# A change to a kernel

A Trainium2 kernel in raw Bass. Each change is traced through the code before it is run; then its result is given, and at the end why.

## The inputs

From the reference program:

~~~python
kernel_name = 'mk_decoder_postln_d1_seqx_r4_c090d8'
~~~

The reference program's inputs, by name, type and shape:

~~~text
x: float32 [4, 512, 512]
ctx_2048: float32 [4, 64, 512]
L0_attn_Wq: float32 [512, 512]
L0_attn_Wk: float32 [512, 512]
L0_attn_Wv: float32 [512, 512]
L0_attn_Wo: float32 [512, 512]
L0_xattn_ln_w: float32 [512]
L0_xattn_ln_b: float32 [512]
L0_xattn_wq: float32 [2048, 512]
L0_xattn_wq_scale: float32 []
L0_xattn_q_in_scale: float32 [512]
L0_xattn_wqx: float32 [2048, 512]
L0_xattn_wqx_scale: float32 []
L0_xattn_qx_in_scale: float32 [512]
L0_xattn_wk: float32 [1024, 512]
L0_xattn_wk_scale: float32 []
L0_xattn_k_in_scale: float32 [512]
L0_xattn_wv: float32 [1024, 512]
L0_xattn_wv_scale: float32 []
L0_xattn_v_in_scale: float32 [512]
L0_xattn_w_kv_x: float32 [2048, 512]
L0_xattn_qln_w: float32 [128]
L0_xattn_qln_b: float32 [128]
L0_xattn_kln_w: float32 [128]
L0_xattn_kln_b: float32 [128]
L0_xattn_qxln_w: float32 [128]
L0_xattn_qxln_b: float32 [128]
L0_xattn_kxln_w: float32 [128]
L0_xattn_kxln_b: float32 [128]
L0_xattn_wproj: float32 [512, 4096]
L0_xattn_proj_w_scale: float32 []
L0_xattn_proj_in_scale: float32 []
L0_xattn_proj_smooth: float32 [4096]
L0_ffn_w_gate_up: float32 [4096, 512]
L0_ffn_w_down: float32 [512, 2048]
~~~

## The kernel

This version passes the check below. Parts that the changes do not touch are left out, as marked.

~~~python
from contextlib import ExitStack
import concourse.bass as bass
from concourse import mybir
F32 = mybir.dt.float32
F16 = mybir.dt.float16
BF16 = mybir.dt.bfloat16
U16 = mybir.dt.uint16
ALU = mybir.AluOpType
ACT = mybir.ActivationFunctionType
AX = mybir.AxisListType
RADD = bass.bass_isa.ReduceOp.add
RMAX = bass.bass_isa.ReduceOp.max
P = 128
NB = 4
S = 512
D = 512
KT = D // P
ST = S // P
NG = 8
SC = 64
F = 2048
FT = F // P
EPS = 1e-5
FP8_MAX = 448.0
FP8_TINY = 2.0 ** -6
FP8_ROUND = 1.5 * 2.0 ** 20
INT_ROUND = 1.5 * 2.0 ** 23
# ... lines 28 to 34 stand in the diff
        self.eng, self.sem, self.base, self.n = eng, sem, 0, 0
    def do(self, ins):
        ins.then_inc(self.sem, 1)
        self.n += 1
    def sync(self):
        self.eng.wait_ge(self.sem, self.base + self.n)
    def enter(self, turn, per_turn):
        self.start, self.per_turn = self.base + self.n, per_turn
        self.base, self.n = turn * per_turn + self.start, 0
    def leave(self, turns):
        assert self.n == self.per_turn, (self.n, self.per_turn)
        self.base, self.n = self.start + turns * self.per_turn, 0
def build(nc, a, out):
    ctx = ExitStack()
    with ctx:
        def sem(name):
            return ctx.enter_context(nc.semaphore(name))
        def sb(stack, name, shape, dt=F32):
            return stack.enter_context(nc.sbuf_tensor(name, shape, dt))
        bank = [ctx.enter_context(nc.psum_tensor(f"bank{i}", [P, 512], F32)) for i in range(8)]
        S0, S1, T0, T1, OB, P0, P1, MB = bank
        SB_, TB_ = [S0, S1], [T0, T1]
        MBh = MB[:, :].bitcast(BF16)
        x1 = sb(ctx, "x1", [P, NB * ST, D])
        identf = sb(ctx, "identf", [P, P])
        identb = sb(ctx, "identb", [P, P], BF16)
        lnc = sb(ctx, "lnc", [P, 2, KT])
        insc = sb(ctx, "insc", [P, 4, KT])
        rinsc = sb(ctx, "rinsc", [P, 4, KT])
        srel = sb(ctx, "srel", [P, 4, KT])
        smax = sb(ctx, "smax", [P, 4])
# ... lines 66 to 71 stand in the diff
        gain2 = sb(ctx, "gain2", [P, 6])
# ... lines 73 to 79 stand in the diff
        rstd = sb(ctx, "rstd", [P, ST])
        yb0 = sb(ctx, "yb0", [P, D], BF16)
        yb = sb(ctx, "yb", [P, D], BF16)
        ymag = sb(ctx, "ymag", [P, D], BF16)
        yck = sb(ctx, "yck", [P, D], BF16)
        ysum = sb(ctx, "ysum", [P, D])
# ... lines 86 to 99 left out
        sm8 = sb(stA, "sm8", [NG, D])
        rs8 = sb(stA, "rs8", [NG, D])
        stA.close()
        stB = ExitStack()
        wst = sb(stB, "wst", [P, KT, NW])
        wh = sb(stB, "wh", [P, KT, NW], F16)
        wl = sb(stB, "wl", [P, KT, NW], F16)
        wpst = sb(stB, "wpst", [P, 4, D])
        wp = sb(stB, "wp", [P, 4, D], BF16)
        wkx = sb(stB, "wkx", [P, KT, 256])
        cT = sb(stB, "cT", [P, KT, NB * SC])
        rsmn = sb(stB, "rsmn", [P, D])
        rsm = sb(stB, "rsm", [P, D])
        raw = sb(stB, "raw", [P, D])
        nq = sb(stB, "nq", [P, 2, D])
        KV = sb(stB, "KV", [P, 2, ST, 256])
        kn = sb(stB, "kn", [P, ST, P])
        KVX = sb(stB, "KVX", [SC, 2, 256])
        kxn = sb(stB, "kxn", [SC, P])
        qT = sb(stB, "qT", [P, 4, S])
        kT = sb(stB, "kT", [P, S])
        kxT = sb(stB, "kxT", [P, SC])
        pr = sb(stB, "pr", [P, 2, S])
        prT = sb(stB, "prT", [P, 2, 2, ST, P])
# ... lines 124 to 132 stand in the diff
        xmx = sb(stB, "xmx", [P, 2, ST])
        on = sb(stB, "on", [P, D])
        cq = sb(stB, "cq", [P, 2, D], BF16)
        cqT = sb(stB, "cqT", [P, 4, P], BF16)
        stB.close()
# ... lines 138 to 164 left out
        scratch = nc.dram_tensor("smooth_gain", (NG, D), F32, kind="Internal").ap()
        names = """small_loaded x_loaded w_loadedq w_loadedk w_loadedv w_loadedo ctx_loaded gain_stored gain_loaded
            wst_loaded wkx_loaded wpst_loaded
            consts_set ident_set insc_ready hlq_ready insc_max smax_ready gain_rows
            dve_own act_own pool_own
            qA_made kA_made sA_made vA_made mA_made yA_made xA_turned
            qA_out kA_out pA_exp vA_out mA_out xA_out
            maxA_ready pA_scaled yA_added varA_ready rstdA_ready xn_ready xq_ready
# ... lines 173 to 179 stand in the diff
            varC_ready rstdC_ready yo_ready""".split()
        s = {n: sem(n) for n in names}
        chunk_loaded = [sem(f"chunk_loaded{i}") for i in range(2)]
        out_stored = [sem(f"out_stored{i}") for i in range(2)]
        xt_loaded = [sem(f"xt_loaded{i}") for i in range(2)]
        block = ctx.enter_context(nc.Block())
        TT = NB * NG
# ... lines 187 to 189 left out
        def _(sp):
# ... lines 191 to 196 left out
            for dst, name in ((lnc[:], "lnc"), (insc[:], "insc"), (hln[:], "hln"), (scal[:], "scal"), (sm8[:], "smooth")):
                sp.dma_start(dst, a[name]).then_inc(s["small_loaded"], 16)
# ... lines 199 to 212 left out
            def load_group(g, first, last):
# ... lines 214 to 229 left out
            sp.wait_ge(s["acc_done"], 4 * TT)
            n = 0
            for turn in range(2):
                for c in range(12):
# ... lines 234 to 237 left out
                    dst = wch[:, n % 2, :]
                    if c < 8:
                        src = ktile(a["wgu"])[:, c // 2, (c % 2) * F:(c % 2 + 1) * F]
                    else:
                        src = ktile(a["wdn"])[:, (c - 8) * 4:(c - 7) * 4, :]
                        dst = dst.rearrange("p (k n) -> p k n", k=4)
                    sp.dma_start(dst, src).then_inc(chunk_loaded[n % 2], 16)
# ... lines 245 to 257 left out
        def _(pe):
# ... lines 259 to 308 left out
            def proj(n, j, b):
                for c in (Q, QX, K, V):
                    lo, hi = WCOL[c]
                    dst = P0[:, lo:hi] if c in (Q, QX) else P1[:, lo - 512:hi - 512]
# ... lines 313 to 327 left out
            def turn_q(n, j):
                pe.wait_ge(s["nq_ready"], 4 * n + j + 1)
# ... lines 330 to 332 left out
            def turn_k(n):
                pe.wait_ge(s["nq_ready"], 4 * n + 4)
                for t in range(ST):
                    ins = nc.tensor.transpose(MB[:, t * P:(t + 1) * P], kn[:, t, :], identf[:])
                ins.then_inc(s["kt_made"], 1)
            def turn_kx(n):
                pe.wait_ge(s["ident_set"], 2)
                pe.wait_ge(s["kt_out"], n + 1)
                nc.tensor.transpose(MB[:, 0:SC], kxn[:, :], identf[0:SC, 0:SC]).then_inc(s["kxt_made"], 1)
            def av(T, st, par, n):
                pe.wait_ge(s["pt_out"], 2 * T + 2)
                pe.wait_ge(s["norm_done"], T) if not (isinstance(T, int) and T == 0) else None
                if st == 0:
                    pe.wait_ge(s["pxt_out"], 2 * n + 2)
                for h in range(2):
                    for t in range(ST):
                        mm(OB[:, h * P:(h + 1) * P], prT[:, st % 2, h, t, :], KV[:, par, t, P:2 * P], start=(t == 0), stop=(t == ST - 1))
                for h in range(2):
                    ins = mm(OB[:, (2 + h) * P:(3 + h) * P], pxT[:, h, st, :], KVX[:, par, P:2 * P], start=True, stop=True)
                ins.then_inc(s["av_made"], 1)
            def turn_c(T, par):
                pe.wait_ge(s["cq_ready"], T + 1)
                for c in range(4):
                    ins = nc.tensor.transpose(MBh[:, c * P:(c + 1) * P], cq[:, par, c * P:(c + 1) * P], identb[:])
# ... lines 357 to 370 left out
            for j in range(4):
# ... lines 372 to 374 left out
                if j:
                    if j > 1:
                        pe.wait_ge(s["qt_out"], j - 1)
                    turn_q(0, j - 1)
            pe.wait_ge(s["qt_out"], 3)
            turn_k(0)
            turn_kx(0)
            def pair(g, b, first, last):
                n = 4 * g + b
                nxt = not (last and b == 3)
                for st in range(ST):
                    T = 4 * n + st
                    lead = 4 * b + st if first else 99
                    if st == 0:
                        pe.wait_ge(s["kt_out"], n + 1)
                        pe.wait_ge(s["qt_out"], 4 * n + 3)
                    for h in range(2):
                        if lead >= 1:
                            pe.wait_ge(s["exp_done"], 2 * T + (h - 1))
# ... lines 394 to 404 stand in the diff
                            if h == 0:
                                pe.wait_ge(s["xexp_done"], n + 1)
                            pe.wait_ge(s["pt_out"], 2 * T + (h - 1))
                            for t in range(ST):
                                ins = nc.tensor.transpose(TB_[h][0:SC, t * P:(t + 1) * P], px[:, h, t, :], identf[:])
                            ins.then_inc(s["pxt_made"], 1)
                    if lead >= 1:
                        av(T - 1, (st - 1) % 4, (b if st else b - 1) % 2, n)
                    if lead >= 2:
                        if st == 0:
                            pe.wait_ge(s["kxt_out"], n + 1)
                        elif st == 1:
                            pe.wait_ge(s["xs_sub"], n + 1)
                        elif nxt:
                            pe.wait_ge(s["qt_out"], 4 * n + 4 + st - 1)
# ... lines 420 to 425 stand in the diff
                            pe.wait_ge(s["pxt_out"], 2 * n + h + 1)
                        elif lead >= 1:
                            pe.wait_ge(s["pt_out"], 2 * T + (h - 1))
# ... lines 429 to 431 left out
                        if h == 0 and (st == 0 or nxt):
                            if lead >= 2:
                                pe.wait_ge(s["ct_out"], T - 1)
                            elif st == 0:
                                pe.wait_ge(s["kxt_out"], n + 1)
                            elif st == 1:
                                pe.wait_ge(s["xs_sub"], n + 1)
                            if st == 0:
# ... lines 440 to 445 stand in the diff
                        if b == 0 and st == 2 and not first:
                            pe.wait_ge(s["wp_ready"], g + 1)
                        if lead >= 3 and (st == 0 or not nxt):
                            pe.wait_ge(s["acc_done"], T - 2)
                        pe.wait_ge(s["raw_out"], 4 * n + 4 + (st + 1 if nxt and st else 0))
                        project_out(T - 2)
                    if st == 0:
                        pe.wait_ge(s["qt_out"], 4 * n + 4)
                        pe.wait_ge(s["kxt_out"], n + 1)
                        for h in range(2):
                            for t in range(ST):
                                ins = mm(MB[:, (h * ST + t) * SC:(h * ST + t + 1) * SC], qT[:, 2 + h, t * P:(t + 1) * P], kxT[:, :], start=True, stop=True)
                        ins.then_inc(s["xs_made"], 1)
                        if nxt:
# ... lines 460 to 464 left out
                            kvx(n + 1, (b + 1) % 4)
                            if lead >= 2:
                                pe.wait_ge(s["acc_done"], T - 1)
# ... lines 468 to 475 stand in the diff
            with pe.Fori(1, NG - 1) as g:
                for b in range(NB):
                    pair(g, b, False, False)
            for b in range(NB):
                pair(NG - 1, b, False, True)
            LT = 4 * TT
            pe.wait_ge(s["ct_out"], LT - 2)
            turn_c(LT - 2, 0)
            av(LT - 1, 3, (NB - 1) % 2, TT - 1)
            pe.wait_ge(s["acc_done"], LT - 2)
            project_out(LT - 2)
            turn_c(LT - 1, 1)
            pe.wait_ge(s["acc_done"], LT - 1)
            project_out(LT - 1)
# ... lines 490 to 494 left out
            def gate_up(t, par, first):
                pe.wait_ge(s["xit_out"], t + 1)
                for j in range(4):
                    for half in range(2):
                        dst = bank[(2 * j + half) % 4]
# ... lines 500 to 505 left out
                        for k in range(KT):
                            ins = mm(dst[:], xiT[:, par, k, :], wgu[:, k, col:col + D], start=(k == 0), stop=(k == KT - 1))
# ... lines 508 to 525 left out
            pe.wait_ge(s["acc_done"], LT)
# ... lines 527 to 542 left out
        def _(act):
            act_f = nc.scalar.activation
            def copy(dst, src):
                return act_f(dst, src, ACT.Copy)
            def x_out(b):
                for k in range(KT):
# ... lines 549 to 551 left out
                    act_f(xL[:, k, :], bank[4 + k][:], ACT.Identity, bias=lnc[:, 1, k:k + 1], scale=lnc[:, 0, k:k + 1]).then_inc(s["xA_out"], 1)
            act.wait_ge(s["small_loaded"], 16 * 5)
            for b in range(NB):
# ... lines 555 to 562 left out
                for e in range(KT):
                    act.wait_ge(s["maxA_ready"], KT * b + e + 1)
                    act_f(pA[:, e, :], bank[4 + e][:], ACT.Exp, bias=mxA[:, e:e + 1], scale=0.25, accum_out=suA[:, e:e + 1]).then_inc(s["pA_exp"], 1)
# ... lines 566 to 572 left out
            def split_high(g):
                act.wait_ge(s["wst_loaded"], 16 * g + 16)
                act.wait_ge(s["insc_ready"], 1)
                for c in (Q, QX, K, V):
                    lo, hi = WCOL[c]
                    for k in range(KT):
                        ins = act_f(wh[:, k, lo:hi], wst[:, k, lo:hi], ACT.Copy, scale=srel[:, c, k:k + 1])
# ... lines 580 to 585 left out
            def raw_kv(n, j, par):
                act.wait_ge(s["proj_q_made"], 4 * n + j + 1)
                if not (isinstance(n, int) and 4 * n + j == 0):
                    act.wait_ge(s["nq_ready"], 4 * n + j)
                copy(raw[:, :], P0[:, :]).then_inc(s["raw_out"], 1)
                act.wait_ge(s["proj_kv_made"], 4 * n + j + 1)
                copy(KV[:, par, j, :], P1[:, 0:256]).then_inc(s["kv_out"], 1)
            def kvx_out(n, par):
                act.wait_ge(s["kvx_made"], n + 1)
                copy(KVX[:, par, :], P1[0:SC, 0:256]).then_inc(s["kvx_out"], 1)
            def qt_out(n, j):
                act.wait_ge(s["qt_made"], 4 * n + j + 1)
                for c in range(2):
                    ins = act_f(qT[:, 2 * c:2 * c + 2, j * P:(j + 1) * P], MB[:, c * 256:(c + 1) * 256].rearrange("p (h s) -> p h s", h=2),
                                ACT.Identity, scale=hlq[:, 2 * c:2 * c + 1], bias=hlq[:, 2 * c + 1:2 * c + 2])
# ... lines 601 to 607 stand in the diff
            act.wait_ge(s["xq_ready"], KT * NB)
            act.wait_ge(s["hlq_ready"], 1)
            split_high(0)
            kvx_out(0, 0)
            for j in range(4):
                raw_kv(0, j, 0)
# ... lines 614 to 619 stand in the diff
                copy(cqT[:, :, :], MBh[:, 0:512].rearrange("p (c s) -> p c s", c=4)).then_inc(s["ct_out"], 1)
            def pair(g, b, first, last):
                n = 4 * g + b
                nxt = not (last and b == 3)
                for st in range(ST):
                    T = 4 * n + st
                    lead = 4 * b + st if first else 99
                    for h in range(2):
                        act.wait_ge(s["max_ready"], 2 * T + h + 1)
# ... lines 629 to 635 stand in the diff
                            act.wait_ge(s["pxt_made"], 2 * n + h + 1)
# ... lines 637 to 642 stand in the diff
                            act.wait_ge(s["av_made"], T - 1)
                        copy(prT[:, st % 2, h].rearrange("p t s -> p (t s)"), TB_[h][:]).then_inc(s["pt_out"], 1)
                        if h == 0:
                            if st == 0:
# ... lines 647 to 652 stand in the diff
                    if st == 0:
                        act.wait_ge(s["xs_sub"], n + 1)
                        act_f(px[:, :, :, :], px[:, :, :, :], ACT.Exp).then_inc(s["xexp_done"], 1)
                        if nxt:
# ... lines 657 to 663 stand in the diff
            for b in range(NB):
                pair(0, b, True, False)
            with act.Fori(1, NG - 1) as g:
                for b in range(NB):
                    pair(g, b, False, False)
            for b in range(NB):
                pair(NG - 1, b, False, True)
            LT = 4 * TT
            ct_out(LT - 2)
            ct_out(LT - 1)
            NT = NB * ST
            for c in range(12):
# ... lines 676 to 678 left out
                act_f(tch[:, :], wch[:, c % 2, :], ACT.Abs, accum_out=asum[:, c:c + 1]).then_inc(s["chunk_abs"], 1)
# ... lines 680 to 684 left out
            def silu(t, par):
                for j in range(4):
# ... lines 687 to 690 left out
                    act_f(hs[:, j % 2, :], bank[(2 * j) % 4][:], ACT.Silu, scale=am2[:, par, 0:1]).then_inc(s["silu_done"], 1)
# ... lines 692 to 697 left out
            def hb_round(t, first):
                for j in range(4):
# ... lines 700 to 702 left out
                    act_f(hb[:, j * D:(j + 1) * D], hi_[:, j * D:(j + 1) * D], ACT.Copy, bias=-INT_ROUND).then_inc(s["hb_ready"], 1)
            xt_out(0, 0, True)
            silu(0, 0)
            def two_tiles(t0, first, last):
                for par in range(2):
                    t = t0 + par
                    f = first and par == 0
                    if not (last and par == 1):
                        xt_out(t + 1, 1 - par, f)
                    hb_round(t, f)
                    if not (last and par == 1):
# ... lines 714 to 716 left out
            with act.Fori(1, NT // 2 - 1) as t2:
# ... lines 718 to 720 left out
        def _(dve):
            v = nc.vector
            own = Chain(dve, s["dve_own"])
# ... lines 724 to 731 stand in the diff
                own.sync()
                own.do(v.tensor_scalar(yck[:], ymag[:], FP8_TINY, FP8_ROUND, ALU.max, ALU.mult))
                own.sync()
                own.do(v.tensor_tensor(ysum[:], yb[:], yck[:], ALU.add))
                own.sync()
                ins = v.tensor_tensor(dst, ysum[:], yck[:], ALU.subtract)
                if done is None:
                    own.do(ins)
                else:
                    ins.then_inc(done, 1)
# ... lines 742 to 748 stand in the diff
            own.sync()
            for c in range(4):
                ins = v.tensor_scalar(srel[:, c, :], insc[:, c, :], rsmax[:, c:c + 1], None, ALU.mult)
            ins.then_inc(s["insc_ready"], 1)
            for slot, c in ((0, Q), (1, Q), (2, QX), (3, QX), (4, K)):
                own.do(v.tensor_tensor(gain[:, slot:slot + 1], scal[:, c:c + 1], smax[:, c:c + 1], ALU.mult))
            own.do(v.memset(gain[:, 5:6], 1.0))
            own.do(v.tensor_tensor(vgain[:], scal[:, V:V + 1], smax[:, V:V + 1], ALU.mult))
            own.do(v.tensor_tensor(pscale[:], scal[:, 4:5], scal[:, 5:6], ALU.mult))
# ... lines 758 to 766 stand in the diff
                for c in range(4):
                    fp8_round(xL[:, k, :], rinsc[:, c, k:k + 1], XQ[:, c, k, b * S:(b + 1) * S],
                              s["xq_ready"] if c == 3 else None)
            def ln_rows(src, dst, done, each, rows):
# ... lines 771 to 773 left out
                for t in range(ST):
                    ins = v.bn_aggr(mv[:, t, :], bnA[:, t, :])
                ins.then_inc(s["varA_ready"], 1)
                dve.wait_ge(s["varA_ready"], rows)
                dve.wait_ge(s["rstdA_ready"], rows)
                for t in range(ST):
                    ins = v.tensor_scalar(dst(t), src(t), mv[:, t, 0:1], rstd[:, t:t + 1], ALU.subtract, ALU.mult)
                    if each:
                        ins.then_inc(done, 1)
# ... lines 783 to 785 left out
            for b in range(NB):
# ... lines 787 to 789 left out
                for e in range(KT):
# ... lines 791 to 793 left out
                    v.tensor_scalar(mxA[:, e:e + 1], riA[:, e:e + 1], -0.25, None, ALU.mult).then_inc(s["maxA_ready"], 1)
                for e in range(KT):
# ... lines 796 to 798 left out
                    v.tensor_scalar(pA[:, e, :], pA[:, e, :], riA[:, e:e + 1], None, ALU.mult).then_inc(s["pA_scaled"], 1)
# ... lines 800 to 802 left out
                for i in range(ST):
                    dve.wait_ge(s["yA_made"], ST * b + i + 1)
                    v.tensor_tensor(x1[:, b * ST + i, :], bank[i][:], x1[:, b * ST + i, :], ALU.add).then_inc(s["yA_added"], 1)
# ... lines 806 to 811 left out
            def split_low(g):
                dve.wait_ge(s["wh_ready"], g + 1)
                for c in (Q, QX, K, V):
                    lo, hi = WCOL[c]
                    for k in range(KT):
                        ins = v.scalar_tensor_tensor(out=wl[:, k, lo:hi], in0=wst[:, k, lo:hi], scalar=srel[:, c, k:k + 1],
                                                     in1=wh[:, k, lo:hi], op0=ALU.mult, op1=ALU.subtract)
                ins.then_inc(s["wl_ready"], 1)
            def head_stats(n, j, par):
                dve.wait_ge(s["raw_out"], 4 * n + j + 1)
                for h in range(4):
                    v.bn_stats(bnB[:, h, :], raw[:, h * P:(h + 1) * P])
                dve.wait_ge(s["kv_out"], 4 * n + j + 1)
                ins = v.bn_stats(bnB[:, 4, :], KV[:, par, j, 0:P])
# ... lines 826 to 842 stand in the diff
                for h in range(4):
                    ins = v.scalar_tensor_tensor(out=on[:, h * P:(h + 1) * P], in0=OB[:, h * P:(h + 1) * P], scalar=ri[:, h:h + 1],
# ... lines 845 to 853 stand in the diff
                                       op0=ALU.mult, op1=ALU.add).then_inc(s["acc_done"], 1)
            def take_gains(g):
                dve.wait_ge(s["gain_loaded"], 16 * g + 16)
# ... lines 857 to 863 stand in the diff
            dve.wait_ge(s["rsm_ready"], 1)
            for j in range(4):
                head_stats(0, j, 0)
                head_norm(0, j, 0)
            def pair(g, b, first, last):
                n = 4 * g + b
                nxt = not (last and b == 3)
# ... lines 871 to 891 stand in the diff
                        own.do(v.tensor_reduce(xmx[:, :, :], xs, AX.X, ALU.max))
                        own.sync()
                        v.tensor_tensor(px[:].rearrange("p h t s -> p (h t) s"), MB[:, :].rearrange("p (u s) -> p u s", s=SC),
                                        xmx[:].rearrange("p h t -> p (h t)").unsqueeze(2).to_broadcast([P, 2 * ST, SC]),
                                        ALU.subtract).then_inc(s["xs_sub"], 1)
                        if nxt:
                            head_stats(n + 1, 0, (b + 1) % 2)
# ... lines 899 to 906 stand in the diff
            for b in range(NB):
                pair(0, b, True, False)
            with dve.Fori(1, NG - 1) as g:
                own.enter(g - 1, PER_GROUP)
                for b in range(NB):
                    pair(g, b, False, False)
            own.leave(NG - 2)
# ... lines 914 to 919 stand in the diff
            dve.wait_ge(s["acc_done"], LT)
            dve.wait_ge(s["ct_out"], LT)
            NT = NB * ST
            dve.wait_ge(s["chunk_abs"], 12)
            own.do(v.tensor_reduce(asum2[:, 0:1], asum[:, 0:8], AX.X, ALU.add))
            v.tensor_reduce(asum2[:, 1:2], asum[:, 8:12], AX.X, ALU.add).then_inc(s["abs_ready"], 1)
            dve.wait_ge(s["absum_ready"], 1)
            own.do(v.tensor_scalar(wsc[:, 0:1], asum3[:, 0:1], 1.0 / (2 * F * D), EPS, ALU.mult, ALU.max))
            own.do(v.tensor_scalar(wsc[:, 1:2], asum3[:, 1:2], 1.0 / (F * D), EPS, ALU.mult, ALU.max))
            own.sync()
            own.do(v.tensor_scalar(wth[:, 0, :], wsc[:], -0.5, None, ALU.mult))
            own.do(v.tensor_scalar(wth[:, 1, :], wsc[:], 0.5, None, ALU.mult))
            own.sync()
            for c in range(12):
# ... lines 934 to 937 left out
                dst = wgu[:, c // 2, (c % 2) * F:(c % 2 + 1) * F] if c < 8 else wdn[:, (c - 8) * 4:(c - 7) * 4, :].rearrange("p k n -> p (k n)")
                v.scalar_tensor_tensor(out=dst, in0=wch[:, c % 2, :], scalar=wth[:, 0, w:w + 1], in1=tch[:],
                                       op0=ALU.is_lt, op1=ALU.subtract).then_inc(s["tern_made"], 1)
                dve.wait_ge(s["tern_made"], c + 1)
            def scales(dst_inv, dst_back, w, src, between=lambda: None):
# ... lines 943 to 945 left out
                own.do(v.tensor_scalar(am[:, 0, 1:2], am[:, 0, 0:1], EPS, 1.0 / 127.0, ALU.max, ALU.mult))
                own.sync()
                own.do(v.reciprocal(dst_inv, am[:, 0, 1:2]))
                own.do(v.tensor_scalar(dst_back, am[:, 0, 1:2], wsc[:, w:w + 1], -1.0, ALU.mult, ALU.mult))
                own.sync()
            def layernorm_row(src, dst, done, count):
                v.bn_stats(bnC[:], src).then_inc(s["varC_ready"], 1)
                dve.wait_ge(s["rstdC_ready"], count)
                ins = v.tensor_scalar(dst, src, mvC[:, 0:1], rsC[:, 0:1], ALU.subtract, ALU.mult)
                if done is None:
                    own.do(ins)
                    own.sync()
                else:
                    ins.then_inc(done, 1)
            def x_prepare(t, par, first):
                layernorm_row(x1[:, t, :], x2[:], None, 1 if first else 2 * t)
                scales(am2[:, par, 2:3], am2[:, par, 0:1], 0, x2[:], lambda: own.do(v.tensor_copy(x1[:, t, :], x2[:])))
                own.do(v.tensor_scalar(xi[:], x2[:], am2[:, par, 2:3], INT_ROUND, ALU.mult, ALU.add))
# ... lines 964 to 966 left out
                v.tensor_scalar(xib[:], xi[:], INT_ROUND, None, ALU.subtract).then_inc(s["xi_made"], 1)
            def h_make(t, par):
                for j in range(4):
                    dve.wait_ge(s["gu_made"], 8 * t + 2 * j + 2)
                    dve.wait_ge(s["silu_done"], 4 * t + j + 1)
                    v.scalar_tensor_tensor(out=hh[:, par, j * D:(j + 1) * D], in0=bank[(2 * j + 1) % 4][:], scalar=am2[:, par, 0:1],
                                           in1=hs[:, j % 2, :], op0=ALU.mult, op1=ALU.mult).then_inc(s["h_made"], 1)
            def h_round(t, par, first):
                dve.wait_ge(s["h_made"], 4 * t + 4)
                scales(am2[:, par, 3:4], am2[:, par, 1:2], 1, hh[:, par, :])
                for j in range(4):
                    if not first:
                        dve.wait_ge(s["hb_ready"], 4 * t + (j - 3))
                    v.tensor_scalar(hi_[:, j * D:(j + 1) * D], hh[:, par, j * D:(j + 1) * D], am2[:, par, 3:4], INT_ROUND,
                                    ALU.mult, ALU.add).then_inc(s["hr_added"], 1)
            def finish(t, par, turn, first, count):
                dve.wait_ge(s["dn_made"], t + 1)
                v.scalar_tensor_tensor(out=xi[:], in0=bank[6][:], scalar=am2[:, par, 1:2], in1=x1[:, t, :],
                                       op0=ALU.mult, op1=ALU.add).then_inc(s["y_ready"], 1)
# ... lines 986 to 991 left out
            def two_tiles(turn, first, last):
                for par in range(2):
                    t = turn * 2 + par
                    f = first and par == 0
                    if not (last and par == 1):
                        x_prepare(t + 1, 1 - par, False)
                    h_round(t, par, f)
                    if not (last and par == 1):
                        h_make(t + 1, 1 - par)
                    finish(t, par, turn, first, 2 * NT if last and par == 1 else 2 * t + 3)
            two_tiles(0, True, False)
            with dve.Fori(1, NT // 2 - 1) as t2:
                own.enter(t2 - 1, PER_TWO)
                two_tiles(t2, False, False)
            own.leave(NT // 2 - 2)
            two_tiles(NT // 2 - 1, False, True)
        @block.gpsimd
        def _(pool):
# ... lines 1010 to 1014 left out
            for m in (identf, identb):
                g.affine_select(out=m[:], in_=m[:], compare_op=ALU.not_equal, fill=1.0, base=0, pattern=[[-1, P]],
                                channel_multiplier=1).then_inc(s["ident_set"], 1)
            for i, c in enumerate((32.0, 1.0 / P, EPS, 0.5, -0.5)):
                own.do(g.memset(cst[:, i, :], c))
            own.do(g.memset(cst[:, 5, 0:1], D / 4.0))
            own.do(g.memset(cst[:, 5, 1:2], 1.0 / D))
            own.sync()
            pool.wait_ge(s["insc_max"], 1)
            g.partition_all_reduce(smax[:], smaxp[:], P, RMAX).then_inc(s["smax_ready"], 1)
            for i in range(2 * NB):
                pool.wait_ge(s["varA_ready"], i + 1)
# ... lines 1027 to 1059 stand in the diff
                own.enter(i - 1, 8)
                pool.wait_ge(s["varC_ready"], i)
                tmp = [rsC[:, k:k + 1] for k in range(1, 8)]
                own.do(g.tensor_tensor(tmp[0], bnC[:, 1:2], bnC[:, 4:5], ALU.subtract))
                own.do(g.tensor_tensor(tmp[1], bnC[:, 2:3], bnC[:, 5:6], ALU.add))
                own.do(g.tensor_tensor(tmp[2], bnC[:, 1:2], bnC[:, 4:5], ALU.add))
                own.sync()
                own.do(g.tensor_tensor(tmp[3], tmp[0], tmp[0], ALU.mult))
                own.sync()
                own.do(g.tensor_tensor(tmp[4], tmp[3], cst[:, 5, 0:1], ALU.mult))
                own.sync()
                own.do(g.tensor_tensor(tmp[5], tmp[4], tmp[1], ALU.add))
                own.sync()
                own.do(g.tensor_tensor(tmp[6], tmp[5], cst[:, 5, 1:2], ALU.mult))
                own.sync()
                own.do(g.tensor_tensor(tmp[4], tmp[6], cst[:, 2, 0:1], ALU.add))
                own.sync()
                g.tensor_tensor(mvC[:, 0:1], tmp[2], cst[:, 3, 0:1], ALU.mult)
                g.tensor_tensor(rsC[:, 0:1], tmp[4], cst[:, 4, 0:1], ALU.pow).then_inc(s["rstdC_ready"], 1)
            own.leave(2 * NB * ST)
def layout(i):
# ... lines 1081 to 1087 left out
    half = NG * 256
    def of(x, g, n):
        return x[g * n:(g + 1) * n]
    return {
        "x": np.asarray(i["x"]),
        "xT": np.asarray(i["x"]).transpose(0, 2, 1),
        "ctxT": np.asarray(i["ctx_2048"]).reshape(NB * SC, D).T,
# ... lines 1095 to 1097 left out
        "hln": np.stack([np.asarray(i[f"L0_xattn_{n}"]) for n in
# ... lines 1099 to 1101 left out
        "smooth": np.stack([np.concatenate([of(smooth, g, 256), of(smooth[half:], g, 256)]) for g in range(NG)]),
        "wcat": np.stack([np.concatenate([of(wq, g, 256), of(wqx, g, 256), of(wk, g, P), of(wv, g, P)]).T for g in range(NG)]),
# ... lines 1104 to 1119 left out
~~~

## The check

Each version is built for the chip and then run in the instruction-level simulator with its race detector on. The run must end, and the outputs must be finite and agree with the reference within bounds. A version can fail by a data race, a semaphore race, a deadlock, NaN or inf, wrong values, a read of memory that it has not written, or a refusal by the build. The simulator fills memory that was never written with NaN and refuses most reads of bytes that still belong to an earlier tile. The race detector takes semaphore waits and drains, with what follows from them, as order. Queue order serves between TensorE's matmuls and transposes, except in the row-tile case below; on another engine it does not order a compute instruction's write after an earlier compute instruction's read, whatever the distance. It also counts as data races, when nothing orders them, two engines on one PSUM bank and 32-partition quadrant, reads included; two matmuls from different row tiles of one tiling mode into one bank and quadrant; and two Pool instructions in which different Q7 cores both read or both write the same 16 partitions, the cores being counted from each operand's start partition. A wait on an engine's compute instruction covers its earlier compute instructions. Most reads of SBUF or PSUM bytes last written under another tensor's name are refused, padding included.

## Change 1, to the kernel above

~~~diff
--- before.py
+++ after.py
@@ -28,7 +28,8 @@
 Q, QX, K, V = range(4)
 WCOL = {Q: (0, 256), QX: (256, 512), K: (512, 640), V: (640, 768)}
 NW = 768
-PER_GROUP = 100
+PER_GROUP = 68
+POOL_GROUP = 48
 PER_TWO = 22
 class Chain:
     def __init__(self, eng, sem):
@@ -66,6 +67,7 @@
         smaxp = sb(ctx, "smaxp", [P, 4])
         rsmax = sb(ctx, "rsmax", [P, 4])
         hln = sb(ctx, "hln", [P, 8])
+        hlk = sb(ctx, "hlk", [P, 1])
         hlq = sb(ctx, "hlq", [P, 4])
         scal = sb(ctx, "scal", [P, 6])
         gain = sb(ctx, "gain", [P, 6])
@@ -73,7 +75,7 @@
         vgain = sb(ctx, "vgain", [P, 1])
         pscale = sb(ctx, "pscale", [P, 1])
         cst = sb(ctx, "cst", [P, 6, 8])
-        C32, C128, CEPS, CHALF, CPOW = (cst[:, i, 0:6] for i in range(5))
+        CEPS, CPOW = cst[:, 2, 0:6], cst[:, 4, 0:6]
         mv = sb(ctx, "mv", [P, ST, 2])
         bnA = sb(ctx, "bnA", [P, ST, 6])
         vE = sb(ctx, "vE", [P, ST])
@@ -124,9 +126,10 @@
         px = sb(stB, "px", [P, 2, ST, SC])
         pxT = sb(stB, "pxT", [SC, 2, ST, P])
         bnB = sb(stB, "bnB", [P, 6, 6])
-        pa = sb(stB, "pa", [P, 8, 8])
-        mean = sb(stB, "mean", [P, 6])
-        rg = sb(stB, "rg", [P, 6])
+        mvB = sb(stB, "mvB", [P, 6, 2])
+        pad = sb(stB, "pad", [P, 1])
+        gvar = sb(stB, "gvar", [P, 2, 6])
+        rdev = sb(stB, "rdev", [P, 6])
         nmx = sb(stB, "nmx", [P, ST, 2])
         su = sb(stB, "su", [P, ST, 4])
         ri = sb(stB, "ri", [P, 4])
@@ -173,7 +176,7 @@
             scores_made proj_q_made proj_kv_made kvx_made av_made pt_made qt_made kt_made kxt_made
             xs_made pxt_made ct_made out_made
             max_ready exp_done raw_out kv_out kvx_out qt_out kt_out kxt_out ct_out pt_out pxt_out xexp_done
-            bn_ready stats_ready nq_ready xs_sub xs_sum norm_done cq_ready acc_done
+            bn_ready stats_ready nq_ready xs_sub xs_sum norm_done yck_ready cq_ready acc_done
             wh_ready wl_ready wp_ready rsm_ready
             abs_ready absum_ready wsc_ready thr_done tern_made chunk_abs
             xi_made xit_made xit_out gu_made silu_done h_made hr_added hb_ready ht_made ht_out dn_made y_ready
@@ -394,11 +397,13 @@
                         if st == 3 and h == 0:
                             pe.wait_ge(s["qt_out"], 4 * n + 4)
                         mm(SB_[h][:], qT[:, h, st * P:(st + 1) * P], kT[:, :], start=True, stop=True).then_inc(s["scores_made"], 1)
-                    if nxt and st >= 1:
+                    def next_proj():
                         if lead >= 3:
                             pe.wait_ge(s["acc_done"], T - 2)
                         pe.wait_ge(s["raw_out"], 4 * n + 4 + st)
                         proj(n + 1, st, (b + 1) % 4)
+                    if nxt and st == 3:
+                        next_proj()
                     if st == 1:
                         for h in range(2):
                             pe.wait_ge(s["ident_set"], 2)
@@ -420,6 +425,8 @@
                         else:
                             pe.wait_ge(s["ct_out"], T - 2)
                         turn_c(T - 2, st % 2)
+                    if nxt and st in (1, 2):
+                        next_proj()
                     for h in range(2):
                         pe.wait_ge(s["exp_done"], 2 * T + h + 1)
                         if st == 1:
@@ -440,6 +447,9 @@
                                 turn_q(n, 3)
                             else:
                                 turn_q(n + 1, st - 1)
+                            if st == 3:
+                                pe.wait_ge(s["qt_out"], 4 * n + 4 + 3)
+                                turn_k(n + 1)
                     if lead >= 2:
                         if first and lead == 2:
                             pe.wait_ge(s["wp_ready"], 1)
@@ -468,8 +478,6 @@
                             pe.wait_ge(s["raw_out"], 4 * n + 4)
                             proj(n + 1, 0, (b + 1) % 4)
                     if st == 3 and nxt:
-                        pe.wait_ge(s["qt_out"], 4 * n + 4 + 3)
-                        turn_k(n + 1)
                         turn_kx(n + 1)
             for b in range(NB):
                 pair(0, b, True, False)
@@ -601,7 +609,8 @@
                 ins.then_inc(s["qt_out"], 1)
             def kt_out(n):
                 act.wait_ge(s["kt_made"], n + 1)
-                act_f(kT[:, :], MB[:, :], ACT.Identity, scale=hln[:, 2:3], bias=hln[:, 3:4]).then_inc(s["kt_out"], 1)
+                act_f(kT[:, :], MB[:, :], ACT.Identity, scale=hlk[:, 0:1], bias=hln[:, 3:4]).then_inc(s["kt_out"], 1)
+            def kxt_out(n):
                 act.wait_ge(s["kxt_made"], n + 1)
                 act_f(kxT[:, :], MB[:, 0:SC], ACT.Identity, scale=hln[:, 6:7], bias=hln[:, 7:8]).then_inc(s["kxt_out"], 1)
             act.wait_ge(s["yA_made"], ST * NB)
@@ -614,6 +623,7 @@
                 if j:
                     qt_out(0, j - 1)
             kt_out(0)
+            kxt_out(0)
             rows_proj(0)
             def ct_out(T):
                 act.wait_ge(s["ct_made"], T + 1)
@@ -629,7 +639,7 @@
                         if lead >= 1:
                             act.wait_ge(s["pt_made"], 2 * T + (h - 1))
                         act_f(pr[:, h, :], SB_[h][:], ACT.Exp, bias=nmx[:, st, h:h + 1], accum_out=su[:, st, h:h + 1]).then_inc(s["exp_done"], 1)
-                    if nxt and st >= 1:
+                    if nxt and st == 3:
                         raw_kv(n + 1, st, (b + 1) % 2)
                     if st == 1:
                         for h in range(2):
@@ -637,6 +647,8 @@
                             copy(pxT[:, h].rearrange("p t s -> p (t s)"), TB_[h][0:SC, :]).then_inc(s["pxt_out"], 1)
                     if lead >= 2:
                         ct_out(T - 2)
+                    if nxt and st in (1, 2):
+                        raw_kv(n + 1, st, (b + 1) % 2)
                     for h in range(2):
                         act.wait_ge(s["pt_made"], 2 * T + h + 1)
                         if h == 0 and lead >= 2:
@@ -647,6 +659,8 @@
                                 qt_out(n, 3)
                             elif nxt:
                                 qt_out(n + 1, st - 1)
+                            if st == 3 and nxt:
+                                kt_out(n + 1)
                     if b == 0 and st == 1 and not first:
                         act.wait_ge(s["out_made"], T - 1)
                         rows_proj(g)
@@ -657,7 +671,7 @@
                             kvx_out(n + 1, (b + 1) % 2)
                             raw_kv(n + 1, 0, (b + 1) % 2)
                     if st == 3 and nxt:
-                        kt_out(n + 1)
+                        kxt_out(n + 1)
                     if st == 3 and b == 2 and not last:
                         act.wait_ge(s["proj_kv_made"], 4 * n + 8)
                         split_high(g + 1)
@@ -724,8 +738,6 @@
             def fp8_round(src, rscale, dst, done=None):
                 own.do(v.tensor_scalar(yb0[:], src, rscale, FP8_MAX, ALU.mult, ALU.min))
                 own.sync()
-                fp8_tail(dst, done)
-            def fp8_tail(dst, done):
                 own.do(v.tensor_scalar(yb[:], yb0[:], -FP8_MAX, None, ALU.max))
                 own.sync()
                 own.do(v.tensor_scalar(ymag[:].bitcast(U16), yb[:].bitcast(U16), 0x7F80, None, ALU.bitwise_and))
@@ -742,7 +754,7 @@
             dve.wait_ge(s["small_loaded"], 16 * 5)
             own.do(v.reciprocal(rinsc[:], insc[:]))
             own.do(v.tensor_scalar(hlq[:, 0:2], hln[:, 0:2], float(P) ** -0.5, None, ALU.mult))
-            v.tensor_scalar(hlq[:, 2:4], hln[:, 4:6], float(P) ** -0.5, None, ALU.mult).then_inc(s["hlq_ready"], 1)
+            own.do(v.tensor_scalar(hlq[:, 2:4], hln[:, 4:6], float(P) ** -0.5, None, ALU.mult))
             v.tensor_reduce(smaxp[:], insc[:], AX.X, ALU.max).then_inc(s["insc_max"], 1)
             dve.wait_ge(s["smax_ready"], 1)
             own.do(v.reciprocal(rsmax[:], smax[:]))
@@ -758,9 +770,10 @@
             own.do(v.reciprocal(rs8[:], sm8[:]))
             own.sync()
             own.do(v.tensor_tensor(gain2[:], gain[:], gain[:], ALU.mult))
+            own.do(v.tensor_tensor(hlq[:, 0:1], hlq[:, 0:1], gain[:, 0:1], ALU.mult))
+            own.do(v.tensor_tensor(hlq[:, 2:3], hlq[:, 2:3], gain[:, 2:3], ALU.mult))
+            v.tensor_tensor(hlk[:], hln[:, 2:3], gain[:, 4:5], ALU.mult).then_inc(s["hlq_ready"], 1)
             v.tensor_scalar(rs8[:, 0:256], rs8[:, 0:256], vgain[0:NG, :], None, ALU.mult).then_inc(s["gain_rows"], 1)
-            own.sync()
-            own.do(v.tensor_scalar(gain2[:], gain2[:], 1.0 / P, None, ALU.mult))
             own.sync()
             def quant_x(b, k):
                 dve.wait_ge(s["xA_out"], KT * b + k + 1)
@@ -826,17 +839,22 @@
                 if j == 0:
                     dve.wait_ge(s["kvx_out"], n + 1)
                     ins = v.bn_stats(bnB[0:SC, 5, :], KVX[:, par, 0:P])
+                own.do(ins)
+                own.sync()
+                v.memset(pad[:], 0.0)
+                for h in range(6 if j == 0 else 5):
+                    ins = v.bn_aggr(mvB[:, h, :], bnB[:, h, :])
                 ins.then_inc(s["bn_ready"], 1)
             def head_norm(n, j, par):
                 dve.wait_ge(s["stats_ready"], 4 * n + j + 1)
                 if j == 0:
-                    v.tensor_scalar(kxn[:, :], KVX[:, par, 0:P], mean[0:SC, 5:6], rg[0:SC, 5:6], ALU.subtract, ALU.mult)
-                v.tensor_scalar(kn[:, j, :], KV[:, par, j, 0:P], mean[:, 4:5], rg[:, 4:5], ALU.subtract, ALU.mult)
+                    v.tensor_scalar(kxn[:, :], KVX[:, par, 0:P], mvB[0:SC, 5, 0:1], rdev[0:SC, 5:6], ALU.subtract, ALU.mult)
+                v.tensor_scalar(kn[:, j, :], KV[:, par, j, 0:P], mvB[:, 4, 0:1], rdev[:, 4:5], ALU.subtract, ALU.mult)
                 for h in range(4):
-                    ins = v.tensor_scalar(nq[:, j % 2, h * P:(h + 1) * P], raw[:, h * P:(h + 1) * P], mean[:, h:h + 1], rg[:, h:h + 1],
+                    ins = v.tensor_scalar(nq[:, j % 2, h * P:(h + 1) * P], raw[:, h * P:(h + 1) * P], mvB[:, h, 0:1], rdev[:, h:h + 1],
                                           ALU.subtract, ALU.mult)
                 ins.then_inc(s["nq_ready"], 1)
-            def attention_rows(T, st):
+            def attention_rows(T, st, later=True):
                 dve.wait_ge(s["av_made"], T + 1)
                 own.do(v.reciprocal(ri[:], su[:, st, :]))
                 own.sync()
@@ -845,9 +863,13 @@
                                                  in1=rsm[:, h * P:(h + 1) * P], op0=ALU.mult, op1=ALU.mult)
                 ins.then_inc(s["norm_done"], 1)
                 dve.wait_ge(s["norm_done"], T + 1)
-                own.do(v.tensor_scalar(yb0[:], on[:], FP8_MAX, None, ALU.min))
-                own.sync()
-                fp8_tail(cq[:, st % 2, :], s["cq_ready"])
+                if later:
+                    dve.wait_ge(s["cq_ready"], T)
+                own.do(v.tensor_scalar(yb[:], on[:], FP8_MAX, -FP8_MAX, ALU.min, ALU.max))
+                own.sync()
+                own.do(v.tensor_scalar(ymag[:].bitcast(U16), yb[:].bitcast(U16), 0x7F80, None, ALU.bitwise_and))
+                own.sync()
+                v.tensor_scalar(yck[:], ymag[:], FP8_TINY, FP8_ROUND, ALU.max, ALU.mult).then_inc(s["yck_ready"], 1)
             def accumulate(T, slot):
                 dve.wait_ge(s["out_made"], T + 1)
                 v.scalar_tensor_tensor(out=x1[:, slot, :], in0=P0[:, :], scalar=pscale[:, 0:1], in1=x1[:, slot, :],
@@ -857,7 +879,7 @@
                 v.tensor_copy(rsm[:], rsmn[:]).then_inc(s["rsm_ready"], 1)
             dve.wait_ge(s["yA_made"], ST * NB)
             dve.wait_ge(s["wh_ready"], 1)
-            own.do(v.memset(bnB[:], 0.0))
+            own.do(v.memset(mvB[:], 0.0))
             own.sync()
             split_low(0)
             take_gains(0)
@@ -871,21 +893,24 @@
                 for st in range(ST):
                     T = 4 * n + st
                     lead = 4 * b + st if first else 99
+                    if lead >= 3:
+                        accumulate(T - 3, (4 * b + st - 3) % 16)
                     for h in range(2):
                         dve.wait_ge(s["scores_made"], 2 * T + h + 1)
                         v.tensor_reduce(nmx[:, st, h:h + 1], SB_[h][:], AX.X, ALU.max, negate=True).then_inc(s["max_ready"], 1)
-                    if nxt and st >= 1:
+                    if nxt and 1 <= st:
+                        head_norm(n + 1, st - 1, (b + 1) % 2)
+                    if nxt and st == 3:
+                        head_stats(n + 1, 3, (b + 1) % 2)
+                        head_norm(n + 1, 3, (b + 1) % 2)
+                    if lead >= 1:
+                        attention_rows(T - 1, (st - 1) % 4, lead > 1)
+                    if nxt and st in (1, 2):
                         head_stats(n + 1, st, (b + 1) % 2)
-                    if lead >= 1:
-                        attention_rows(T - 1, (st - 1) % 4)
-                    if nxt and st >= 1:
-                        head_norm(n + 1, st, (b + 1) % 2)
                     if b == 0 and st == 0 and not first:
                         dve.wait_ge(s["norm_done"], T)
                         take_gains(g)
                         dve.wait_ge(s["rsm_ready"], g + 1)
-                    if lead >= 2:
-                        accumulate(T - 2, (4 * b + st - 2) % 16)
                     if st == 0:
                         dve.wait_ge(s["xs_made"], n + 1)
                         xs = MB[:, :].rearrange("p (h t s) -> p h t s", h=2, t=ST)
@@ -899,8 +924,6 @@
                         dve.wait_ge(s["xexp_done"], n + 1)
                         v.tensor_reduce(su[:, :, 2:4].rearrange("p t h -> p h t"), px[:, :, :, :], AX.X, ALU.add).then_inc(s["xs_sum"], 1)
                         dve.wait_ge(s["xs_sum"], n + 1)
-                        if nxt:
-                            head_norm(n + 1, 0, (b + 1) % 2)
                     if st == 3 and b == 2 and not last:
                         dve.wait_ge(s["proj_kv_made"], 4 * n + 8)
                         split_low(g + 1)
@@ -914,6 +937,7 @@
             for b in range(NB):
                 pair(NG - 1, b, False, True)
             LT = 4 * TT
+            accumulate(LT - 3, 13)
             attention_rows(LT - 1, 3)
             accumulate(LT - 2, 14)
             accumulate(LT - 1, 15)
@@ -1027,33 +1051,41 @@
                 own.do(g.tensor_tensor(vE[:], mv[:, :, 1], cst[:, 2, 0:ST], ALU.add))
                 own.sync()
                 g.tensor_tensor(rstd[:], vE[:], cst[:, 4, 0:ST], ALU.pow).then_inc(s["rstdA_ready"], 1)
-            st_ = [pa[:, i, 0:6] for i in range(8)]
-            even, m2e, odd, m2o = (bnB[:, :, i] for i in (1, 2, 4, 5))
-            base = own.n
-            own.n = 0
-            own.base = base
-            with pool.Fori(1, 4 * TT + 1) as i:
-                own.enter(i - 1, 9)
-                pool.wait_ge(s["bn_ready"], i)
-                own.do(g.tensor_tensor(st_[0], even, odd, ALU.add))
-                own.do(g.tensor_tensor(st_[1], even, odd, ALU.subtract))
-                own.do(g.tensor_tensor(st_[2], m2e, m2o, ALU.add))
-                own.sync()
-                own.do(g.tensor_tensor(st_[3], st_[1], st_[1], ALU.mult))
-                own.sync()
-                own.do(g.tensor_tensor(st_[4], st_[3], C32, ALU.mult))
-                own.sync()
-                own.do(g.tensor_tensor(st_[5], st_[4], st_[2], ALU.add))
-                own.sync()
-                own.do(g.tensor_tensor(st_[6], st_[5], gain2[:], ALU.mult))
-                own.sync()
-                own.do(g.tensor_tensor(st_[7], st_[6], CEPS, ALU.add))
-                own.sync()
-                own.do(g.tensor_tensor(st_[3], st_[7], CPOW, ALU.pow))
-                own.sync()
-                g.tensor_tensor(mean[:], st_[0], CHALF, ALU.mult)
-                g.tensor_tensor(rg[:], st_[3], gain[:], ALU.mult).then_inc(s["stats_ready"], 1)
-            own.leave(4 * TT)
+            def deviations(tile):
+                pool.wait_ge(s["bn_ready"], tile + 1)
+                own.do(g.tensor_tensor(gvar[:, 0, :], mvB[:, :, 1], gain2[:], ALU.mult))
+                own.sync()
+                own.do(g.tensor_tensor(gvar[:, 1, :], gvar[:, 0, :], CEPS, ALU.add))
+                own.sync()
+                g.tensor_tensor(rdev[:], gvar[:, 1, :], CPOW, ALU.pow).then_inc(s["stats_ready"], 1)
+            def round_rows(T, st):
+                pool.wait_ge(s["yck_ready"], T + 1)
+                own.do(g.tensor_tensor(ysum[:], yb[:], yck[:], ALU.add))
+                own.sync()
+                g.tensor_tensor(cq[:, st % 2, :], ysum[:], yck[:], ALU.subtract).then_inc(s["cq_ready"], 1)
+            def pair(gr, b, first, last):
+                n = 4 * gr + b
+                nxt = not (last and b == 3)
+                for st in range(ST):
+                    T = 4 * n + st
+                    if nxt and st == 3:
+                        deviations(4 * n + 4 + 3)
+                    if not (first and b == 0 and st == 0):
+                        round_rows(T - 1, (st - 1) % 4)
+                    if nxt and st < 3:
+                        deviations(4 * n + 4 + st)
+            for j in range(4):
+                deviations(j)
+            for b in range(NB):
+                pair(0, b, True, False)
+            with pool.Fori(1, NG - 1) as gr:
+                own.enter(gr - 1, POOL_GROUP)
+                for b in range(NB):
+                    pair(gr, b, False, False)
+            own.leave(NG - 2)
+            for b in range(NB):
+                pair(NG - 1, b, False, True)
+            round_rows(4 * TT - 1, 3)
             pool.wait_ge(s["abs_ready"], 1)
             g.partition_all_reduce(asum3[:], asum2[:], P, RADD).then_inc(s["absum_ready"], 1)
             with pool.Fori(1, 2 * NB * ST + 1) as i:
~~~

### Trace

1. Hunks in order.
 - Constants: `PER_GROUP` goes from 100 to 68, and `POOL_GROUP = 48` is new.
 - SBUF: `hlk`, `mvB`, `pad`, `gvar`, `rdev` are added; `pa`, `mean`, `rg` are removed. The `cst` aliases are cut.
 - Semaphores: `yck_ready` is added.
 - PE: `next_proj` moves later for st 1 and 2. `turn_k(n + 1)` moves ahead, into the `turn_q` place at st 3.
 - ACT: `kt_out` is split, with `kxt_out` separate; `raw_kv` and `kt_out` move to match PE; `kT` is scaled by `hlk`.
 - DVE prelude: the gains are folded into `hlq` and `hlk`, and `gain2` loses its 1/P.
 - DVE stats: `head_stats` adds `bn_aggr` into `mvB`; `head_norm` reads `mvB` and `rdev`.
 - DVE `attention_rows`: it stops at `yck`, and Pool finishes `cq`.
 - DVE initialisation: `memset(bnB)` becomes `memset(mvB)`.
 - DVE `pair`: `accumulate(T - 2)` late in a step becomes `accumulate(T - 3)` at its start. `head_norm` is shifted one step, except for j = 3, which stays at st 3.
 - Pool: the moment loop becomes `deviations`, `round_rows` and `pair`.

2. Chain counts. The old group had 16 rows of 6 own steps plus 4 for `xmx`, giving 100. The new `attention_rows` has 3 (`ri`, `yb`, `ymag`), giving 48. `head_stats` adds 1 each, giving 16, and `xmx` gives 4. The sum is 68. Pool has 16 × 2 in `deviations` and 16 × 1 in `round_rows`, giving 48. Both asserts hold.

3. Gains. Is `hlq` rewritten before its first write has landed? Its writes are own-counted, and `own.sync()` after the `rs8` reciprocal precedes the products. The `hlk` instruction carries `hlq_ready`, and a wait on it covers the earlier products, so ACT's `act.wait_ge(s["hlq_ready"], 1)` orders them. Algebra: `bn_aggr` yields a variance already divided by the count, so dropping 1/P from `gain2` agrees. The removed factor `gain` returns through `hlq` columns 0 and 2 and through `hlk`; slot 5 has gain 1.0. Values agree.

4. First use of `bnB`. The prelude calls `head_stats(0, 0, 0)`. Writers: four `v.bn_stats(bnB[:, h, :], ...)`, one into `bnB[:, 4, :]`, and `ins = v.bn_stats(bnB[0:SC, 5, :], KVX[:, par, 0:P])` with SC = 64. Slot 5 is therefore written on partitions 0 to 63 only. Reader: `for h in range(6 if j == 0 else 5): ins = v.bn_aggr(mvB[:, h, :], bnB[:, h, :])`. At j = 0, h = 5 this reads `bnB[:, 5, :]` on all 128 partitions.

5. Who writes partitions 64 to 127 of that slot? Before the change it was `own.do(v.memset(bnB[:], 0.0))`, needed because Pool read all of `bnB[:, :, i]`. The diff replaces that line by `v.memset(mvB[:], 0.0)`. No printed line writes the other half under the name `bnB`. `bnB` lives in `stB`, opened after `stA.close()`, so those bytes are either untouched or hold another tensor's data. The zeros in `mvB` do not help, because the aggregate's input is `bnB`. The bad values would stay out of `kxn`, which uses `mvB[0:SC, 5, 0:1]` and `rdev[0:SC, 5:6]`, but the read itself is what the check forbids. This is a fault on every schedule, in the first `head_stats`.

6. `mvB`, `bnB` and `rdev` reuse. Can `head_stats` of tile k + 1 overwrite `mvB` while `head_norm` of tile k reads it? ACT's `raw_kv` waits `nq_ready` ≥ 4n + j before `raw_out`, and `head_stats` waits `raw_out` before anything else, so tile k's norm is complete. `bnB` reads end at `bn_ready`, which leads through `stats_ready` to that same norm. Pool's `rdev` write waits `bn_ready`, which follows it. The `bn_stats` results are fenced by `own.sync()` before `bn_aggr`. Closed.

7. `cq` handoff. DVE writes `yb` and `yck`; Pool reads them after `yck_ready`. The next `attention_rows` has `dve.wait_ge(s["cq_ready"], T)`, so Pool is finished with row T − 1. At T = 0, `later` is false and `yb`'s earlier users were in the prelude. Pool's order per step (deviations before rows at st 3, rows before deviations otherwise) matches DVE's order. Inputs and output are SBUF, so Pool may touch them.

8. The moved accumulate. At T = 4 (group 0, b = 1, st = 0, lead = 4), PE does `project_out(2)`, then later `pe.wait_ge(s["acc_done"], T - 1)`, needing 3, before `proj(n + 1, 0, ...)`. DVE ran `accumulate(0)` at T = 3 and runs `accumulate(1)` at T = 4, so `acc_done` is 2. Does DVE reach `accumulate(2)` without PE? That call stands at the start of T = 5.

9. Before T = 5, DVE runs `head_stats(n + 1, 0, (b + 1) % 2)` at T = 4 with n = 1, waiting `raw_out` ≥ 9. ACT increments that in `raw_kv(2, 0, ...)` after `proj_q_made` ≥ 9, which PE's `proj(2, 0)` gives, which stands behind `acc_done` ≥ 3. The cycle PE → DVE → ACT → PE closes. Formerly `accumulate(T - 2)` ran before the `xs` part of the same step and met the wait. `acc_done` has no other printed incrementer. This is a second fault, a hang, met in the second pair.

10. Remaining places. At T = 1 to 3 no such wait binds. `next_proj` waits `acc_done` ≥ T − 2, which `accumulate(T - 3)` at the step's start now provides. At st 3, `turn_k(n + 1)` overwrites MB after `qt_out` 4n + 7, then `turn_kx` waits `kt_out`. SBUF shrinks: 304 bytes of `pa`, `mean`, `rg` go and 128 come. One more semaphore is harmless.

11. Weighing. Two faults are certain. The half-unwritten slot 5 is read in the prelude's first `head_stats`, before any pair starts; the hang arises only at T = 4. The forecast is a read of memory not written under that name, met first; had it gone unnoticed, the run would stall.

Verdict before the run: it reads memory that it has not written, or goes out of bounds (chance of passing: 2 in 100).

### Result

The version read memory that it had not written, or went out of bounds.

~~~text
RuntimeError: Attempt to read data for sbuf tensor bnB (id: 73) accessed memory that's potentially conflicting with
  - xL (line 54, 
~~~

## Why change 1 failed

Another version passed the same check. Against the failing version:

~~~diff
--- before.py
+++ after.py
@@ -843,7 +843,8 @@
                 own.sync()
                 v.memset(pad[:], 0.0)
                 for h in range(6 if j == 0 else 5):
-                    ins = v.bn_aggr(mvB[:, h, :], bnB[:, h, :])
+                    rows = SC if h == 5 else P
+                    ins = v.bn_aggr(mvB[0:rows, h, :], bnB[0:rows, h, :])
                 ins.then_inc(s["bn_ready"], 1)
             def head_norm(n, j, par):
                 dve.wait_ge(s["stats_ready"], 4 * n + j + 1)
@@ -893,7 +894,7 @@
                 for st in range(ST):
                     T = 4 * n + st
                     lead = 4 * b + st if first else 99
-                    if lead >= 3:
+                    if lead >= 3 and st != 1:
                         accumulate(T - 3, (4 * b + st - 3) % 16)
                     for h in range(2):
                         dve.wait_ge(s["scores_made"], 2 * T + h + 1)
@@ -919,6 +920,8 @@
                         v.tensor_tensor(px[:].rearrange("p h t s -> p (h t) s"), MB[:, :].rearrange("p (u s) -> p u s", s=SC),
                                         xmx[:].rearrange("p h t -> p (h t)").unsqueeze(2).to_broadcast([P, 2 * ST, SC]),
                                         ALU.subtract).then_inc(s["xs_sub"], 1)
+                        if lead >= 2:
+                            accumulate(T - 2, (4 * b - 2) % 16)
                         if nxt:
                             head_stats(n + 1, 0, (b + 1) % 2)
                         dve.wait_ge(s["xexp_done"], n + 1)
~~~

The first `head_stats(0, 0, 0)` writes slot 5 of `bnB` on partitions 0 to 63 only: `ins = v.bn_stats(bnB[0:SC, 5, :], KVX[:, par, 0:P])`, with `SC = 64`. The new loop `for h in range(6 if j == 0 else 5)` then runs `v.bn_aggr(mvB[:, h, :], bnB[:, h, :])`, which at h = 5 reads all 128 partitions. The change turned `own.do(v.memset(bnB[:], 0.0))` into a memset of `mvB`, so partitions 64 to 127 of slot 5 are never written under the name `bnB`. The message names `bnB` and the older tensor `xL`, whose bytes likely lie there. The rule, from the check: "Most reads of SBUF or PSUM bytes last written under another tensor's name are refused, padding included."

In the kernel before the change that memset protected Pool's full-height reads.

The repair's `rows = SC if h == 5 else P` limits both operands to the written rows. That cures it; the upper half of `mvB` slot 5, which Pool's `mvB[:, :, 1]` reads, is covered by the memset of `mvB`.

On a chip this read would do no visible damage: `kxn` takes only `mvB[0:SC, 5, 0:1]` and `rdev[0:SC, 5:6]`, and the Trainium skill's Vector page says VectorE has no cross-partition path in such work, each lane being independent. Not run.

The trace in hindsight. The forecast was right. Steps 4 and 5 decided it: slot 5 written on 64 partitions, read on 128, its memset gone. On step 5's doubt whose bytes were there, the message, cut off as printed, names `xL` as potentially conflicting. The second fault of steps 8 and 9, `acc_done` stuck at 2 while PE needs 3 at T = 4, was not reached by this run. The passing version does not have it: `accumulate(T - 2, (4 * b - 2) % 16)` now stands before `head_stats(n + 1, 0, ...)` at st 0, and st 1 skips its accumulate. Step 9 took the opening of `raw_kv` and `head_stats` from printed lines; step 8's wait on `acc_done` and the `proj(n + 1, 0, ...)` after it are printed too, with lines 460 to 464 left out only before `kvx`.

To carry over. When a change drops or retargets a memset, compare the partitions each remaining writer covers with those each new reader spans, slot by slot, before the first read.
